# First full raw-semaphore kernel for the gated WKV mixer plus top-8 mixture of experts: staged weights, startup buffers overlaid on late weight columns, five hand-ordered engine programs

A Trainium2 kernel in raw Bass, reviewed for correctness before it was run.

## The reference

~~~python
import numpy as np
import jax
import jax.numpy as jnp
def _softmax(x, axis=-1):
    return jax.nn.softmax(x, axis=axis)
def _gelu(x):
    return jax.nn.gelu(x, approximate=True)
def _silu(x):
    return jax.nn.silu(x)
def _sigmoid(x):
    return jax.nn.sigmoid(x)
def _layernorm(x, axis=-1, eps=1e-05):
    m = jnp.mean(x, axis=axis, keepdims=True)
    v = jnp.var(x, axis=axis, keepdims=True)
    return (x - m) / jnp.sqrt(v + eps)
def _scatter_add(tgt, idx, src, axis=0):
    return tgt.at[idx].add(src)
def _segment_sum(src, seg, n):
    return jax.ops.segment_sum(src, seg, n)
kernel_name = 'mk_flamingo_gated_d1_seqx_r8_988d96'
def setup_inputs(seed: int=0):
    np.random.seed(seed)
    _w = jnp.asarray
    def _rec_inputs():
        import jax
        import jax.numpy as jnp
        _rk = jax.random.key(seed)
        x = 0.000341 + 1 * jax.random.normal(jax.random.fold_in(_rk, 1), (16, 128, 256), jnp.float32)
        _lenS = 128 - jax.random.randint(jax.random.fold_in(_rk, 7), (16,), 0, max(1, 128 // 4) + 1, jnp.int32)
        _lenS2 = 128 - jax.random.randint(jax.random.fold_in(_rk, 8), (16,), 0, max(1, 128 // 4) + 1, jnp.int32)
        _ctx_2048P = jax.random.normal(jax.random.fold_in(_rk, 11), (16, 16, 256), jnp.float32)
        _ctx_2048c = jax.random.dirichlet(jax.random.fold_in(_rk, 511), 0.3 * jnp.ones((16,), jnp.float32), (16, 128))
        _ctx_2048t = jnp.einsum('bsk,bkd->bsd', _ctx_2048c, _ctx_2048P)
        _ctx_2048t = _ctx_2048t * jax.lax.rsqrt(jnp.mean(jnp.square(_ctx_2048t)) + 1e-12) * 0.953939
        ctx_2048 = -1.47943e-05 + 1.00017 * (_ctx_2048t + 0.3 * jax.random.normal(jax.random.fold_in(_rk, 611), (16, 128, 256), jnp.float32))
        _g = jax.random.normal(jax.random.fold_in(_rk, 9001), (2, 1), jnp.float32)
        _g = jnp.sign(_g) * jnp.maximum(jnp.abs(_g), 1.0) + (_g == 0) * 1.0
        g_xattn = _g[0]
        g_ffn = _g[1]
        return (x, ctx_2048, g_xattn, g_ffn)
    x, ctx_2048, g_xattn, g_ffn = _rec_inputs()
    def _L0_xattn_setup():
        import jax, jax.numpy as jnp
        import numpy as np
        def _wkv(time_decay, time_first, k, v):
            w = -jnp.exp(time_decay)
            u = time_first
            B, T, C = k.shape
            aa = jnp.zeros((B, C), dtype=k.dtype)
            bb = jnp.zeros((B, C), dtype=k.dtype)
            pp = jnp.full((B, C), -1e+38, dtype=k.dtype)
            def step(carry, kv_t):
                aa, bb, pp = carry
                kt, vt = kv_t
                ww = u + kt
                q = jnp.maximum(pp, ww)
                e1 = jnp.exp(pp - q)
                e2 = jnp.exp(ww - q)
                y_t = (e1 * aa + e2 * vt) / (e1 * bb + e2)
                ww2 = pp + w
                q2 = jnp.maximum(ww2, kt)
                e1b = jnp.exp(ww2 - q2)
                e2b = jnp.exp(kt - q2)
                new_carry = (e1b * aa + e2b * vt, e1b * bb + e2b, q2)
                return (new_carry, y_t)
            ks = jnp.transpose(k, (1, 0, 2))
            vs = jnp.transpose(v, (1, 0, 2))
            _, ys = jax.lax.scan(step, (aa, bb, pp), (ks, vs))
            return jnp.transpose(ys, (1, 0, 2))
        key = jax.random.key(seed)
        k1, k2, k3, k4 = jax.random.split(key, 4)
        B, T, C = (8, 128, 256)
        return {'batch_size': B, 'seq_len': T, 'embedding_dim': C, 'time_decay': jax.random.normal(k1, (C,), dtype=jnp.float32), 'time_first': jax.random.normal(k2, (C,), dtype=jnp.float32), 'k': jax.random.normal(k3, (B, T, C), dtype=jnp.float32), 'v': jax.random.normal(k4, (B, T, C), dtype=jnp.float32)}
    _L0_xattn_all = _L0_xattn_setup()
    _L0_xattn_in = {k: v for k, v in _L0_xattn_all.items() if k in ('time_decay', 'time_first')}
    del _L0_xattn_all
    def _L0_ffn_setup():
        import jax
        import jax.numpy as jnp
        import numpy as np
        NUM_EXPERTS = 32
        HIDDEN = 256
        INTER = 96
        TOP_K = 8
        TAU = 0.05
        BATCH, SEQ = (2, 128)
        key = jax.random.key(seed)
        k1, k2, k3, k4 = jax.random.split(key, 4)
        return {'hidden_states': jax.random.normal(k1, (BATCH, SEQ, HIDDEN), dtype=jnp.float32), 'gate_weight': jax.random.normal(k2, (NUM_EXPERTS, HIDDEN), dtype=jnp.float32) * 0.02, 'gate_up_proj': jax.random.normal(k3, (NUM_EXPERTS, 2 * INTER, HIDDEN), dtype=jnp.float32) * 0.02, 'down_proj': jax.random.normal(k4, (NUM_EXPERTS, HIDDEN, INTER), dtype=jnp.float32) * 0.02, 'layer_alpha': jnp.array(1.0, dtype=jnp.float32)}
    _L0_ffn_all = _L0_ffn_setup()
    _L0_ffn_in = {k: v for k, v in _L0_ffn_all.items() if k in ('gate_weight', 'gate_up_proj', 'down_proj', 'layer_alpha')}
    del _L0_ffn_all
    return {'x': x, 'ctx_2048': ctx_2048, 'g_xattn': g_xattn, 'g_ffn': g_ffn, 'L0_xattn_time_decay': _L0_xattn_in['time_decay'], 'L0_xattn_time_first': _L0_xattn_in['time_first'], 'L0_ffn_gate_weight': _L0_ffn_in['gate_weight'], 'L0_ffn_gate_up_proj': _L0_ffn_in['gate_up_proj'], 'L0_ffn_down_proj': _L0_ffn_in['down_proj'], 'L0_ffn_layer_alpha': _L0_ffn_in['layer_alpha']}
def reference(x, ctx_2048, g_xattn, g_ffn, L0_xattn_time_decay, L0_xattn_time_first, L0_ffn_gate_weight, L0_ffn_gate_up_proj, L0_ffn_down_proj, L0_ffn_layer_alpha):
    import jax
    import jax.numpy as jnp
    def _L0_xattn_ref(batch_size, seq_len, embedding_dim, time_decay, time_first, k, v):
        import jax, jax.numpy as jnp
        import numpy as np
        def _wkv(time_decay, time_first, k, v):
            w = -jnp.exp(time_decay)
            u = time_first
            B, T, C = k.shape
            aa = jnp.zeros((B, C), dtype=k.dtype)
            bb = jnp.zeros((B, C), dtype=k.dtype)
            pp = jnp.full((B, C), -1e+38, dtype=k.dtype)
            def step(carry, kv_t):
                aa, bb, pp = carry
                kt, vt = kv_t
                ww = u + kt
                q = jnp.maximum(pp, ww)
                e1 = jnp.exp(pp - q)
                e2 = jnp.exp(ww - q)
                y_t = (e1 * aa + e2 * vt) / (e1 * bb + e2)
                ww2 = pp + w
                q2 = jnp.maximum(ww2, kt)
                e1b = jnp.exp(ww2 - q2)
                e2b = jnp.exp(kt - q2)
                new_carry = (e1b * aa + e2b * vt, e1b * bb + e2b, q2)
                return (new_carry, y_t)
            ks = jnp.transpose(k, (1, 0, 2))
            vs = jnp.transpose(v, (1, 0, 2))
            _, ys = jax.lax.scan(step, (aa, bb, pp), (ks, vs))
            return jnp.transpose(ys, (1, 0, 2))
        assert seq_len <= 128
        return _wkv(time_decay, time_first, k, v)
    def _L0_ffn_ref(hidden_states, gate_weight, gate_up_proj, down_proj, layer_alpha):
        import jax
        import jax.numpy as jnp
        import numpy as np
        NUM_EXPERTS = 32
        HIDDEN = 256
        INTER = 96
        TOP_K = 8
        TAU = 0.05
        BATCH, SEQ = (2, 128)
        B, S, H = hidden_states.shape
        x = hidden_states.reshape(-1, H)
        T = x.shape[0]
        logits = x @ gate_weight.T
        probs = jax.nn.softmax(logits.astype(jnp.float32), axis=-1).astype(logits.dtype)
        topv, topi = jax.lax.top_k(probs, TOP_K)
        topv = topv / jnp.clip(topv.sum(axis=-1, keepdims=True), 1e-12)
        scaled = topv * layer_alpha.astype(topv.dtype)
        active = scaled >= TAU
        empty = ~jnp.any(active, axis=-1)
        fallback = jnp.arange(TOP_K)[None, :] == jnp.argmax(scaled, axis=-1)[:, None]
        active = active | empty[:, None] & fallback
        routing_weights = topv * active.astype(topv.dtype)
        routing_weights = routing_weights / jnp.clip(routing_weights.sum(axis=-1, keepdims=True), 1e-12)
        combine = jnp.zeros((T, NUM_EXPERTS), dtype=x.dtype)
        combine = combine.at[jnp.arange(T)[:, None], topi].add(routing_weights)
        def expert_step(acc, xs):
            w_gu, w_d, c_e = xs
            gu = x @ w_gu.T
            g, u = jnp.split(gu, 2, axis=-1)
            h = jax.nn.silu(g) * u
            acc = acc + h @ w_d.T * c_e[:, None]
            return (acc, None)
        out, _ = jax.lax.scan(expert_step, jnp.zeros_like(x), (gate_up_proj, down_proj, combine.T))
        return out.reshape(B, S, H)
    x = x + jnp.tanh(g_xattn[0]) * _L0_xattn_ref(16, 128, 256, L0_xattn_time_decay, L0_xattn_time_first, _layernorm(x, axis=-1), ctx_2048)
    x = x + jnp.tanh(g_ffn[0]) * _L0_ffn_ref(_layernorm(x, axis=-1), L0_ffn_gate_weight, L0_ffn_gate_up_proj, L0_ffn_down_proj, L0_ffn_layer_alpha)
    return x
_drawn_inputs = setup_inputs
def setup_inputs(seed=0):
    import zlib
    import numpy as np
    out = dict(_drawn_inputs(seed))
    spreads = {}
    factors = {'L0_ffn_gate_weight': 8.0, 'L0_ffn_gate_up_proj': 8.0, 'L0_ffn_down_proj': 8.0}
    for name, (base, spread) in spreads.items():
        noise = np.random.default_rng([zlib.crc32(name.encode()), seed]).standard_normal(out[name].shape)
        drawn = base * np.exp(spread * noise) if base else spread * noise
        out[name] = jnp.asarray(drawn.astype(out[name].dtype))
    for name, factor in factors.items():
        out[name] = (out[name] * factor).astype(out[name].dtype)
    return out
~~~

## The kernel

A first version; none has passed the check yet.

The kernel keeps all 24 expert weight blocks in SBUF as fp16 high and low halves and streams 96 units (4 token groups × 24 blocks) through gate/up, spread and down matmuls. The WKV scan, layer norms and routing of the next token group run one batch row per step inside that stream. The first four batches are done at once in "wide" buffers that sit in the second half of `w_hi` and `w_lo` until those columns are needed. All ordering uses counting semaphores: credits remove negative wait values, and `Chain` links order dependent Vector instructions.

~~~python
from contextlib import ExitStack
import concourse.bass as bass
from concourse import mybir
F32 = mybir.dt.float32
F16 = mybir.dt.float16
BF16 = mybir.dt.bfloat16
ALU = mybir.AluOpType
ACT = mybir.ActivationFunctionType
AX = mybir.AxisListType.X
P = 128
B, T, C = 16, 128, 256
KH = C // P
NTOK = B * T
BG = 4
GTOK = BG * T
NG = B // BG
NE, TOPK, INTER = 32, 8, 96
TAU = 0.05
NJ = NE * INTER // P
WT_COLS = 2 * KH * P + C
UPS = 6
SPG = NJ // UPS
NSTEP = NG * SPG
EPS = 1e-5
NEG = -1e38
WSCALE = 64.0
XSCALE = 256.0
GU_UNSCALE = 1.0 / (WSCALE * XSCALE)
CREDIT = 3
HEAD_LINKS, TAIL_LINKS = 14, 27
class Chain:
    def __init__(self, eng, sem, base):
        self.eng, self.sem, self.base, self.n = eng, sem, base, 0
    def link(self, ins):
        self.n += 1
        ins.then_inc(self.sem, 1)
        self.eng.wait_ge(self.sem, self.base + self.n)
def rwkv_moe_kernel(nc, x, xt, ctx, params, gate_wt, weights, out):
    with ExitStack() as st:
        def sb(name, shape, dt):
            return st.enter_context(nc.sbuf_tensor(name, shape, dt))
        def sem(name):
            return st.enter_context(nc.semaphore(name))
        w_hi = sb("w_hi", [P, NJ * WT_COLS], F16)
        w_lo = sb("w_lo", [P, NJ * WT_COLS], F16)
        w_stage = sb("w_stage", [P, 3, WT_COLS], F32)
        x_nat = sb("x_nat", [P, B, C], F32)
        xT = sb("xT", [P, KH, NTOK], F32)
        ctxT = sb("ctxT", [P, KH, NTOK], F32)
        xn_hi = sb("xn_hi", [P, KH, NTOK], F16)
        xn_lo = sb("xn_lo", [P, KH, NTOK], F16)
        combT = sb("combT", [3 * NE, NTOK], BF16)
        expert_of = sb("expert_of", [3 * NE, NE, INTER], BF16)
        hidden = sb("hidden", [P, 3, GTOK], F32)
        h_hi = sb("h_hi", [P, 3, GTOK], F16)
        h_lo = sb("h_lo", [P, 3, GTOK], F16)
        par = sb("par", [P, 8], F32)
        gate_w = sb("gate_w", [P, KH, NE], F32)
        ident = sb("ident", [P, P], F32)
        ident16 = sb("ident16", [P, P], BF16)
        zeros16 = sb("zeros16", [P, P], F16)
        ones32 = sb("ones32", [P, NE], F32)
        decay = sb("decay", [P, KH], F32)
        tg = sb("tg", [P, 4], F32)
        halfpow = sb("halfpow", [P, BG], F32)
        class Work:
            pass
        def make_work(nb, take, tag):
            w = Work()
            w.nb, w.S = nb, KH * nb
            S = w.S
            w.k = take([P, S, T + 1])
            w.pp = take([P, S, T + 1])
            w.dec = take([P, S, T + 1])
            w.kv = take([P, S, T + 1])
            w.aa = take([P, S, T + 1])
            w.bb = take([P, S, T + 1])
            w.e12 = take([P, 2 * S, T])
            w.e34 = sb(f"e34{tag}", [P, 2 * S, T + 1], F32)[:]
            w.t2 = sb(f"t2{tag}", [P, S, T], F32)[:]
            w.xn = x_nat[:, 0:BG, :] if nb == BG else sb(f"xn{tag}", [P, 1, C], F32)[:]
            w.x2 = None if nb == BG else sb(f"x2{tag}", [P, S, T], F32)[:]
            w.xf = w.e12 if nb == BG else sb(f"xf{tag}", [P, S, T], F32)[:]
            for name, cols in (("st", 6), ("mv", 2), ("ve", 1), ("rs", 1), ("nt", 1), ("st2", 6), ("mv2", 2),
                               ("ve2", 1), ("rs2", 1), ("nt2", 1), ("lg", NE), ("v8", 8), ("nmx", 1), ("E", NE), ("e8", 8),
                               ("left", NE), ("s8", 1), ("r8", 1), ("vn", NE), ("act", NE), ("mem", NE),
                               ("any", 1), ("tgt", 1), ("eq", NE), ("cs", NE), ("wg", NE), ("ws", 1), ("rw", 1),
                               ("c", NE), ("res", NE)):
                setattr_(w, name, sb(name + tag, [P, nb, cols], F32)[:])
            w.c3 = sb(f"c3{tag}", [P, nb, 3, NE], BF16)[:]
            return w
        def setattr_(w, name, value):
            w.__dict__[name] = value
        late = {0: [w_hi, NJ // 2 * WT_COLS], 1: [w_lo, NJ // 2 * WT_COLS]}
        def take_late(shape):
            n = shape[1] * shape[2]
            for key in (0, 1):
                buf, at = late[key]
                if at + 2 * n <= NJ * WT_COLS:
                    late[key][1] = at + 2 * n
                    return buf[:, at:at + 2 * n].bitcast(F32).rearrange("p (s t) -> p s t", s=shape[1])
            raise ValueError("the startup's buffers don't fit")
        counter = [0]
        def take_own(shape):
            counter[0] += 1
            return sb(f"work{counter[0]}", shape, F32)[:]
        wide = make_work(BG, take_late, "_w")
        one = make_work(1, take_own, "_1")
        ps_gu = st.enter_context(nc.psum_tensor("ps_gu", [P, 2, 2, GTOK], F32))
        ps_acc = st.enter_context(nc.psum_tensor("ps_acc", [P, KH, GTOK], F32))
        ps_cb = st.enter_context(nc.psum_tensor("ps_cb", [P, GTOK], F32))
        ps_misc = st.enter_context(nc.psum_tensor("ps_misc", [P, GTOK], F32))
        gu_flat = ps_gu[:].rearrange("p a b n -> p (a b n)")
        wide.ps_kT = gu_flat[:, 0:KH * GTOK].rearrange("p (s t) -> p s t", t=T)
        wide.ps_nat = gu_flat[:, KH * GTOK:2 * KH * GTOK].rearrange("p (b c) -> p b c", c=C)
        wide.ps_xnT = wide.ps_kT
        wide.ps_lg = ps_cb[:, 0:BG * NE].rearrange("p (b e) -> p b e", e=NE)
        wide.ps_cT = ps_misc[:].bitcast(BF16)[0:3 * NE, 0:BG * T].rearrange("p (b t) -> p b t", t=T)
        one.ps_kT = ps_misc[:, C:2 * C].rearrange("p (s t) -> p s t", t=T)
        one.ps_nat = ps_misc[:, 0:C].rearrange("p (b c) -> p b c", c=C)
        one.ps_xnT = ps_misc[:, 0:C].rearrange("p (s t) -> p s t", t=T)
        one.ps_lg = ps_misc[:, 0:NE].rearrange("p (b e) -> p b e", e=NE)
        one.ps_cT = ps_misc[:].bitcast(BF16)[0:3 * NE, 0:T].rearrange("p (b t) -> p b t", t=T)
        x0_loaded = sem("x0_loaded")
        xrest_loaded = sem("xrest_loaded")
        w_loaded = [sem(f"w_loaded{i}") for i in range(3)]
        passed = sem("passed")
        consts_ready = sem("consts_ready")
        pool_step = sem("pool_step")
        pads_ready = sem("pads_ready")
        decay_exp = sem("decay_exp")
        wh_ready = sem("wh_ready")
        ws_ready = sem("ws_ready")
        w_ready = sem("w_ready")
        head_step = sem("head_step")
        var1_ready, rs1_ready, xn1_ready = sem("var1_ready"), sem("rs1_ready"), sem("xn1_ready")
        kT_ready, k_ready = sem("kT_ready"), sem("k_ready")
        d34_ready, d12_ready, e34_ready, e12_ready = (sem(n) for n in ("d34_ready", "d12_ready", "e34_ready", "e12_ready"))
        kv_ready, t2_ready, x2_ready = sem("kv_ready"), sem("t2_ready"), sem("x2_ready")
        x2_stored = sem("x2_stored")
        tail_step = sem("tail_step")
        nat_ready, var2_ready, rs2_ready, xn2_ready = (sem(n) for n in ("nat_ready", "var2_ready", "rs2_ready", "xn2_ready"))
        xnT_ready, xf_ready, xh_ready, xl_ready = (sem(n) for n in ("xnT_ready", "xf_ready", "xh_ready", "xl_ready"))
        lg_ready, nmx_ready, exp_ready, c3_ready = (sem(n) for n in ("lg_ready", "nmx_ready", "exp_ready", "c3_ready"))
        lg_taken = sem("lg_taken")
        cT_ready, comb_ready = sem("cT_ready"), sem("comb_ready")
        gu_done = sem("gu_done")
        cb_done = sem("cb_done")
        silu_ready = sem("silu_ready")
        prod_ready = sem("prod_ready")
        h_ready = sem("h_ready")
        hh_ready = sem("hh_ready")
        hl_ready = sem("hl_ready")
        down_done = sem("down_done")
        evac_ready = sem("evac_ready")
        out_done = sem("out_done")
        block = st.enter_context(nc.Block())
        def lone_wait(eng):
            eng.sem_inc(passed, 1)
        @block.sync
        def _(sp):
            for j in range(NJ):
                if j >= 3:
                    sp.wait_ge(w_ready, j - 2)
                sp.dma_start(w_stage[:, j % 3, :], weights[j]).then_inc(w_loaded[j % 3], 16)
                if j == 2:
                    for g in range(1, NG):
                        sp.dma_start(x_nat[:, BG * g:BG * g + BG, :],
                                     x[BG * g:BG * g + BG].rearrange("b t c -> t b c")).then_inc(xrest_loaded, 16)
                        sp.dma_start(xT[:, :, bass.ts(g, GTOK)], xt[g]).then_inc(xrest_loaded, 16)
                        sp.dma_start(ctxT[:, :, bass.ts(g, GTOK)], ctx[g]).then_inc(xrest_loaded, 16)
            for g in range(NG):
                sp.wait_ge(evac_ready, g + 1)
                sp.dma_start(out[g], xT[:, :, bass.ts(g, GTOK)]).then_inc(out_done, 16)
            sp.wait_ge(out_done, 16 * NG)
        def weight_high(act, j, slot, arrivals):
            act.wait_ge(w_loaded[slot], 16 * arrivals)
            nc.scalar.activation(w_hi[:, bass.ds(j * WT_COLS, WT_COLS)], w_stage[:, slot, :], ACT.Copy,
                                 scale=WSCALE).then_inc(wh_ready, 1)
        def head_act_k(act, w, ci):
            act.wait_ge(kT_ready, ci + 1)
            act.wait_ge(d34_ready, ci)
            nc.scalar.copy(w.k[:, :, 1:], w.ps_kT).then_inc(k_ready, 1)
        def head_act_exp(act, w, ci):
            act.wait_ge(d34_ready, ci + 1)
            nc.scalar.activation(w.e34[:, :, 1:], w.e34[:, :, 1:], ACT.Exp).then_inc(e34_ready, 1)
            act.wait_ge(d12_ready, ci + 1)
            nc.scalar.activation(w.e12, w.e12, ACT.Exp).then_inc(e12_ready, 1)
        def tail_act_x(act, w, b, ci):
            act.wait_ge(xnT_ready, ci + 1)
            act.wait_ge(xl_ready, ci)
            nc.scalar.activation(w.xf[:, 0:w.S, :], w.ps_xnT, ACT.Copy, scale=XSCALE).then_inc(xf_ready, 1)
            act.wait_ge(xf_ready, ci + 1)
            for kh in range(KH):
                last = nc.scalar.copy(xn_hi[:, kh, bass.ds(b * T, w.nb * T)],
                                      w.xf[:, kh * w.nb:(kh + 1) * w.nb, :].rearrange("p s t -> p (s t)"))
            last.then_inc(xh_ready, 1)
        def tail_act_exp(act, w, ci):
            act.wait_ge(nmx_ready, ci + 1)
            for i in range(w.nb):
                last = nc.scalar.activation(w.E[:, i, :], w.lg[:, i, :], ACT.Exp, bias=w.nmx[:, i, :])
            last.then_inc(exp_ready, 1)
        def tail_act_comb(act, w, b, ci):
            act.wait_ge(cT_ready, ci + 1)
            nc.scalar.copy(combT[:, bass.ds(b * T, w.nb * T)], w.ps_cT.rearrange("p b t -> p (b t)")).then_inc(comb_ready, 1)
        def unit_act_silu(act, n, s):
            act.wait_ge(gu_done, n + 1)
            act.wait_ge(hl_ready, n - 2 + CREDIT)
            nc.scalar.activation(hidden[:, s % 3, :], ps_gu[:, s % 2, 0, :], ACT.Silu,
                                 scale=GU_UNSCALE).then_inc(silu_ready, 1)
        def unit_act_high(act, n, s):
            act.wait_ge(h_ready, n + 1 + CREDIT)
            act.wait_ge(down_done, n - 2 + CREDIT)
            nc.scalar.copy(h_hi[:, s % 3, :], hidden[:, s % 3, :]).then_inc(hh_ready, 1)
        @block.scalar
        def _(act):
            act.dma_start(par[:], params).then_inc(x0_loaded, 16)
            act.dma_start(x_nat[:, 0:BG, :], x[0:BG].rearrange("b t c -> t b c")).then_inc(x0_loaded, 16)
            act.dma_start(xT[:, :, 0:GTOK], xt[0]).then_inc(x0_loaded, 16)
            act.dma_start(ctxT[:, :, 0:GTOK], ctx[0]).then_inc(x0_loaded, 16)
            act.dma_start(gate_w[:], gate_wt).then_inc(x0_loaded, 16)
            act.wait_ge(x0_loaded, 5 * 16)
            nc.scalar.activation(decay[:], par[:, 0:2], ACT.Exp)
            nc.scalar.activation(tg[:, 0:2], par[:, 4:6], ACT.Tanh).then_inc(decay_exp, 1)
            for j in range(3):
                weight_high(act, j, j % 3, j // 3 + 1)
            head_act_k(act, wide, 0)
            head_act_exp(act, wide, 0)
            for j in range(3, UPS):
                weight_high(act, j, j % 3, j // 3 + 1)
            tail_act_x(act, wide, 0, 0)
            tail_act_exp(act, wide, 0)
            tail_act_comb(act, wide, 0, 0)
            head_act_k(act, one, 1)
            head_act_exp(act, one, 1)
            def step(t, prep, tail, head):
                b = t + BG
                ci = t + 1
                for s in range(UPS):
                    n = UPS * t + s
                    unit_act_silu(act, n, s)
                    if prep:
                        weight_high(act, (t + 1) * UPS + s, s % 3, (t + 1) * 2 + s // 3 + 1)
                    unit_act_high(act, n, s)
                    if tail and s == 1:
                        tail_act_x(act, one, b, ci)
                    if tail and s == 2:
                        tail_act_exp(act, one, ci)
                    if head and s == 3:
                        head_act_k(act, one, ci + 1)
                    if head and s == 4:
                        head_act_exp(act, one, ci + 1)
                    if tail and s == 3:
                        tail_act_comb(act, one, b, ci)
            with act.Fori(0, SPG - 1) as t:
                step(t, True, True, True)
            with act.Fori(SPG - 1, NSTEP - SPG - 1) as t:
                step(t, False, True, True)
            step(NSTEP - SPG - 1, False, True, False)
            with act.Fori(NSTEP - SPG, NSTEP) as t:
                step(t, False, False, False)
        def weight_low(pool, j, slot, arrivals):
            pool.wait_ge(w_loaded[slot], 16 * arrivals)
            pool.wait_ge(wh_ready, j + 1)
            lone_wait(pool)
            nc.gpsimd.tensor_scalar(w_stage[:, slot, :], w_stage[:, slot, :], WSCALE, None, ALU.mult).then_inc(ws_ready, 1)
            pool.wait_ge(ws_ready, j + 1)
            lone_wait(pool)
            col = bass.ds(j * WT_COLS, WT_COLS)
            nc.gpsimd.tensor_tensor(w_lo[:, col], w_stage[:, slot, :], w_hi[:, col], ALU.subtract).then_inc(w_ready, 1)
        def rsqrt_pool(pool, ve, rs, ready, done, ci):
            pool.wait_ge(ready, ci + 1)
            nc.gpsimd.tensor_tensor(rs, ve, halfpow[:, 0:ve.shape[1]].unsqueeze(2), ALU.pow).then_inc(done, 1)
        def head_pool_v(pool, w, b, ci):
            S = w.S
            v = ctxT[:, :, bass.ds(b * T, w.nb * T)]
            pool.wait_ge(e34_ready, ci + 1)
            lone_wait(pool)
            for kh in range(KH):
                vk = v[:, kh, :].rearrange("p (s t) -> p s t", t=T)
                seg = slice(kh * w.nb, (kh + 1) * w.nb)
                last = nc.gpsimd.tensor_tensor(w.kv[:, seg, 1:], w.e34[:, S + seg.start:S + seg.stop, 1:], vk, ALU.mult)
            last.then_inc(kv_ready, 1)
            pool.wait_ge(e12_ready, ci + 1)
            lone_wait(pool)
            for kh in range(KH):
                vk = v[:, kh, :].rearrange("p (s t) -> p s t", t=T)
                seg = slice(kh * w.nb, (kh + 1) * w.nb)
                last = nc.gpsimd.tensor_tensor(w.t2[:, seg, :], w.e12[:, S + seg.start:S + seg.stop, :], vk, ALU.mult)
            last.then_inc(t2_ready, 1)
        def head_pool_store(pool, w, b, ci):
            pool.wait_ge(x2_ready, ci + 1)
            lone_wait(pool)
            nc.gpsimd.tensor_copy(xT[:, :, bass.ds(b * T, T)], w.x2).then_inc(x2_stored, 1)
        def tail_pool_x(pool, w, b, ci):
            pool.wait_ge(xh_ready, ci + 1)
            lone_wait(pool)
            for kh in range(KH):
                col = bass.ds(b * T, w.nb * T)
                last = nc.gpsimd.tensor_tensor(xn_lo[:, kh, col],
                                               w.xf[:, kh * w.nb:(kh + 1) * w.nb, :].rearrange("p s t -> p (s t)"),
                                               xn_hi[:, kh, col], ALU.subtract)
            last.then_inc(xl_ready, 1)
        def unit_pool_low(pool, n, s):
            pool.wait_ge(hh_ready, n + 1)
            nc.gpsimd.tensor_tensor(h_lo[:, s % 3, :], hidden[:, s % 3, :], h_hi[:, s % 3, :],
                                    ALU.subtract).then_inc(hl_ready, 1)
        @block.gpsimd
        def _(pool):
            pool.sem_inc(hl_ready, CREDIT)
            nc.gpsimd.memset(halfpow[:], -0.5)
            nc.gpsimd.memset(ident[:], 0.0)
            nc.gpsimd.memset(ident16[:], 0.0)
            nc.gpsimd.memset(zeros16[:], 0.0)
            nc.gpsimd.memset(ones32[:], 1.0)
            nc.gpsimd.memset(expert_of[:], 0.0).then_inc(pool_step, 1)
            pool.wait_ge(pool_step, 1)
            for m in (ident, ident16):
                last = nc.gpsimd.affine_select(out=m[:], in_=m[:], compare_op=ALU.not_equal, fill=1.0, base=0,
                                               pattern=[[-1, P]], channel_multiplier=1)
            last.then_inc(consts_ready, 1)
            for part in range(3):
                nc.gpsimd.affine_select(out=expert_of[:], in_=expert_of[:], compare_op=ALU.not_equal,
                                        fill=GU_UNSCALE, base=-part * NE, pattern=[[-1, NE], [0, INTER]],
                                        channel_multiplier=1).then_inc(pool_step, 1)
                pool.wait_ge(pool_step, part + 2)
            pool.sem_inc(consts_ready, 1)
            rsqrt_pool(pool, wide.ve, wide.rs, var1_ready, rs1_ready, 0)
            for j in range(3):
                weight_low(pool, j, j % 3, j // 3 + 1)
            head_pool_v(pool, wide, 0, 0)
            rsqrt_pool(pool, wide.ve2, wide.rs2, var2_ready, rs2_ready, 0)
            for j in range(3, UPS):
                weight_low(pool, j, j % 3, j // 3 + 1)
            tail_pool_x(pool, wide, 0, 0)
            rsqrt_pool(pool, one.ve, one.rs, var1_ready, rs1_ready, 1)
            head_pool_v(pool, one, BG, 1)
            def step(t, prep, tail, head):
                b = t + BG
                ci = t + 1
                for s in range(UPS):
                    n = UPS * t + s
                    unit_pool_low(pool, n, s)
                    if prep:
                        weight_low(pool, (t + 1) * UPS + s, s % 3, (t + 1) * 2 + s // 3 + 1)
                    if tail and s == 0:
                        head_pool_store(pool, one, b, ci)
                        rsqrt_pool(pool, one.ve2, one.rs2, var2_ready, rs2_ready, ci)
                    if tail and s == 1:
                        tail_pool_x(pool, one, b, ci)
                    if head and s == 1:
                        rsqrt_pool(pool, one.ve, one.rs, var1_ready, rs1_ready, ci + 1)
                    if head and s == 4:
                        head_pool_v(pool, one, b + 1, ci + 1)
            with pool.Fori(0, SPG - 1) as t:
                step(t, True, True, True)
            with pool.Fori(SPG - 1, NSTEP - SPG - 1) as t:
                step(t, False, True, True)
            step(NSTEP - SPG - 1, False, True, False)
            with pool.Fori(NSTEP - SPG, NSTEP) as t:
                step(t, False, False, False)
        def stats(ch, src, w, st_, mv, ve, ready):
            for i in range(w.nb):
                last = nc.vector.bn_stats(st_[:, i, :], src(i))
            ch.link(last)
            lone_wait(ch.eng)
            for i in range(w.nb):
                last = nc.vector.bn_aggr(mv[:, i, :], st_[:, i, :])
            ch.link(last)
            nc.vector.tensor_scalar(ve, mv[:, :, 1:2], EPS, None, ALU.add).then_inc(ready, 1)
        def normalise(dve, ch, src, dst, w, mv, ve, rs, nt, pooled, ci, done):
            dve.wait_ge(pooled, ci + 1)
            ch.link(nc.vector.tensor_tensor(nt, ve, rs, ALU.mult))
            ch.link(nc.vector.tensor_tensor(nt, nt, rs, ALU.mult))
            ch.link(nc.vector.tensor_scalar(nt, nt, -0.5, 1.5, ALU.mult, ALU.add))
            ch.link(nc.vector.tensor_tensor(rs, nt, rs, ALU.mult))
            for i in range(w.nb):
                last = nc.vector.tensor_scalar(dst(i), src(i), mv[:, i, 0:1], rs[:, i, :], ALU.subtract, ALU.mult)
            last.then_inc(done, 1)
        def head_chain(dve, ci):
            return Chain(dve, head_step, HEAD_LINKS * ci)
        def tail_chain(dve, ci):
            return Chain(dve, tail_step, TAIL_LINKS * ci)
        def head_dve_stats(dve, ch, w, b, ci):
            stats(ch, lambda i: x_nat[:, b + i, :] if isinstance(b, int) else x_nat[:, bass.ds(b, 1), :].rearrange("p a c -> p (a c)"),
                  w, w.st, w.mv, w.ve, var1_ready)
        def head_dve_norm(dve, ch, w, b, ci):
            dve.wait_ge(kT_ready, ci)
            normalise(dve, ch, lambda i: x_nat[:, b + i, :] if isinstance(b, int) else x_nat[:, bass.ds(b, 1), :].rearrange("p a c -> p (a c)"),
                      lambda i: w.xn[:, i, :], w, w.mv, w.ve, w.rs, w.nt, rs1_ready, ci, xn1_ready)
        def head_dve_max(dve, ch, w, ci):
            S, nb = w.S, w.nb
            dve.wait_ge(k_ready, ci + 1)
            ch.link(nc.vector.tensor_tensor_scan(w.pp.rearrange("p s t -> p (s t)"), w.dec.rearrange("p s t -> p (s t)"),
                                                 w.k.rearrange("p s t -> p (s t)"), NEG, ALU.add, ALU.max))
            key, before, after = w.k[:, :, 1:], w.pp[:, :, 0:T], w.pp[:, :, 1:]
            dve.wait_ge(e12_ready, ci)
            for kh in range(KH):
                seg = slice(kh * nb, (kh + 1) * nb)
                nc.vector.scalar_tensor_tensor(w.e34[:, seg, 1:], before[:, seg, :], decay[:, kh:kh + 1],
                                               after[:, seg, :], ALU.add, ALU.subtract)
            nc.vector.tensor_tensor(w.e34[:, S:, 1:], key, after, ALU.subtract).then_inc(d34_ready, 1)
            for kh in range(KH):
                seg = slice(kh * nb, (kh + 1) * nb)
                last = nc.vector.scalar_tensor_tensor(w.e12[:, S + seg.start:S + seg.stop, :], key[:, seg, :],
                                                      par[:, 2 + kh:3 + kh], before[:, seg, :], ALU.add, ALU.subtract)
            ch.link(last)
            ch.link(nc.vector.tensor_scalar(w.e12[:, 0:S, :], w.e12[:, S:, :], -1.0, 0.0, ALU.mult, ALU.min))
            nc.vector.tensor_scalar(w.e12[:, S:, :], w.e12[:, S:, :], 0.0, None, ALU.min).then_inc(d12_ready, 1)
        def head_dve_scan(dve, ch, w, ci):
            flat = lambda a: a.rearrange("p s t -> p (s t)")
            dve.wait_ge(e34_ready, ci + 1)
            nc.vector.tensor_tensor_scan(flat(w.bb), flat(w.e34[:, 0:w.S, :]), flat(w.e34[:, w.S:, :]), 0.0,
                                         ALU.mult, ALU.add)
            dve.wait_ge(kv_ready, ci + 1)
            ch.link(nc.vector.tensor_tensor_scan(flat(w.aa), flat(w.e34[:, 0:w.S, :]), flat(w.kv), 0.0,
                                                 ALU.mult, ALU.add))
        def head_dve_out(dve, ch, w, b, ci):
            dve.wait_ge(e12_ready, ci + 1)
            S = w.S
            e1, e2 = w.e12[:, 0:S, :], w.e12[:, S:, :]
            den, num = w.bb[:, :, 0:T], w.aa[:, :, 0:T]
            nc.vector.tensor_tensor(den, den, e1, ALU.mult)
            ch.link(nc.vector.tensor_tensor(num, num, e1, ALU.mult))
            nc.vector.tensor_tensor(den, den, e2, ALU.add)
            dve.wait_ge(t2_ready, ci + 1)
            ch.link(nc.vector.tensor_tensor(num, num, w.t2, ALU.add))
            ch.link(nc.vector.reciprocal(den, den))
            ch.link(nc.vector.tensor_tensor(num, num, den, ALU.mult))
            if w.x2 is not None:
                dve.wait_ge(nat_ready, ci)
                dve.wait_ge(x2_stored, ci - 1)
            for kh in range(KH):
                v = xT[:, kh, bass.ds(b * T, w.nb * T)].rearrange("p (s t) -> p s t", t=T)
                dst = v if w.x2 is None else w.x2[:, kh * w.nb:(kh + 1) * w.nb, :]
                last = nc.vector.scalar_tensor_tensor(dst, num[:, kh * w.nb:(kh + 1) * w.nb, :], tg[:, 0:1], v,
                                                      ALU.mult, ALU.add)
            last.then_inc(x2_ready, 1)
            assert ch.n <= HEAD_LINKS, ch.n
            if ch.n < HEAD_LINKS:
                dve.sem_inc(head_step, HEAD_LINKS - ch.n)
        def tail_dve_stats(dve, ch, w, ci):
            dve.wait_ge(nat_ready, ci + 1)
            stats(ch, lambda i: w.ps_nat[:, i, :], w, w.st2, w.mv2, w.ve2, var2_ready)
        def tail_dve_norm(dve, ch, w, ci):
            dve.wait_ge(xnT_ready, ci)
            dst = (lambda i: w.t2.rearrange("p s t -> p (s t)")[:, i * C:(i + 1) * C])
            normalise(dve, ch, lambda i: w.ps_nat[:, i, :], dst, w, w.mv2, w.ve2, w.rs2, w.nt2, rs2_ready, ci, xn2_ready)
        def tail_dve_logits(dve, ch, w, ci):
            dve.wait_ge(lg_ready, ci + 1)
            nc.vector.tensor_scalar(w.lg, w.ps_lg, 1.0 / XSCALE, None, ALU.mult).then_inc(lg_taken, 1)
            dve.wait_ge(lg_taken, ci + 1)
            lone_wait(dve)
            for i in range(w.nb):
                last = nc.vector.max(w.v8[:, i, :], w.lg[:, i, :])
            ch.link(last)
            nc.vector.tensor_scalar(w.nmx, w.v8[:, :, 0:1], -1.0, None, ALU.mult).then_inc(nmx_ready, 1)
        def tail_dve_route(dve, ch, w, ci):
            nbs = range(w.nb)
            dve.wait_ge(exp_ready, ci + 1)
            lone_wait(dve)
            for i in nbs:
                last = nc.vector.max(w.e8[:, i, :], w.E[:, i, :])
            ch.link(last)
            lone_wait(dve)
            for i in nbs:
                last = nc.vector.match_replace(w.left[:, i, :], w.e8[:, i, :], w.E[:, i, :], -1.0)
            nc.vector.reduce_sum(w.s8, w.e8, AX)
            ch.link(nc.vector.tensor_scalar(w.tgt, w.e8[:, :, 0:1], tg[:, 2:3], None, ALU.mult))
            nc.vector.tensor_scalar(w.mem, w.left, 0.0, None, ALU.is_lt)
            ch.link(nc.vector.scalar_tensor_tensor(w.tgt, w.e8[:, :, 7:8], tg[:, 3:4], w.tgt, ALU.mult, ALU.add))
            ch.link(nc.vector.reciprocal(w.r8, w.s8))
            for i in nbs:
                last = nc.vector.tensor_scalar(w.vn[:, i, :], w.E[:, i, :], w.r8[:, i, :], None, ALU.mult)
            ch.link(last)
            ch.link(nc.vector.tensor_scalar(w.act, w.vn, par[:, 6:7], TAU, ALU.mult, ALU.is_ge))
            nc.vector.tensor_tensor(w.act, w.act, w.mem, ALU.mult)
            for i in nbs:
                last = nc.vector.scalar_tensor_tensor(w.eq[:, i, :], w.E[:, i, :], w.tgt[:, i, :], w.mem[:, i, :],
                                                      ALU.is_equal, ALU.mult)
            ch.link(last)
            nc.vector.reduce_max(w.any, w.act, AX)
            for i in nbs:
                last = nc.vector.tensor_tensor_scan(w.cs[:, i, :], ones32[:], w.eq[:, i, :], 0.0, ALU.mult, ALU.add)
            ch.link(last)
            ch.link(nc.vector.scalar_tensor_tensor(w.eq, w.cs, 1.0, w.eq, ALU.is_equal, ALU.mult))
            ch.link(nc.vector.tensor_scalar(w.any, w.any, -1.0, 1.0, ALU.mult, ALU.add))
            for i in nbs:
                last = nc.vector.scalar_tensor_tensor(w.act[:, i, :], w.eq[:, i, :], w.any[:, i, :], w.act[:, i, :],
                                                      ALU.mult, ALU.max)
            ch.link(last)
            ch.link(nc.vector.tensor_tensor(w.wg, w.vn, w.act, ALU.mult))
            ch.link(nc.vector.reduce_sum(w.ws, w.wg, AX))
            ch.link(nc.vector.tensor_scalar(w.ws, w.ws, 1e-12, None, ALU.max))
            ch.link(nc.vector.reciprocal(w.rw, w.ws))
            for i in nbs:
                last = nc.vector.tensor_scalar(w.c[:, i, :], w.wg[:, i, :], w.rw[:, i, :], None, ALU.mult)
            ch.link(last)
            dve.wait_ge(cT_ready, ci)
            ch.link(nc.vector.tensor_copy(w.c3[:, :, 0, :], w.c))
            ch.link(nc.vector.tensor_tensor(w.res, w.c, w.c3[:, :, 0, :], ALU.subtract))
            ch.link(nc.vector.tensor_copy(w.c3[:, :, 1, :], w.res))
            nc.vector.tensor_tensor(w.c3[:, :, 2, :], w.res, w.c3[:, :, 1, :], ALU.subtract).then_inc(c3_ready, 1)
            assert ch.n <= TAIL_LINKS, ch.n
            if ch.n < TAIL_LINKS:
                dve.sem_inc(tail_step, TAIL_LINKS - ch.n)
        def unit_dve(dve, n, s):
            dve.wait_ge(silu_ready, n + 1)
            nc.vector.tensor_tensor(hidden[:, s % 3, :], hidden[:, s % 3, :], ps_gu[:, s % 2, 1, :],
                                    ALU.mult).then_inc(prod_ready, 1)
            dve.wait_ge(prod_ready, n + 1 + CREDIT)
            dve.wait_ge(cb_done, n + 1)
            nc.vector.tensor_tensor(hidden[:, s % 3, :], hidden[:, s % 3, :], ps_cb[:], ALU.mult).then_inc(h_ready, 1)
        def evacuate(dve, g):
            dve.wait_ge(down_done, NJ * (g + 1) + CREDIT)
            if not (isinstance(g, int) and g == 0):
                dve.wait_ge(x2_stored, BG * g)
            for m in range(KH):
                v = xT[:, m, bass.ts(g, GTOK)]
                last = nc.vector.scalar_tensor_tensor(v, ps_acc[:, m, :], tg[:, 1:2], v, ALU.mult, ALU.add)
            last.then_inc(evac_ready, 1)
        @block.vector
        def _(dve):
            dve.sem_inc(prod_ready, CREDIT)
            dve.sem_inc(h_ready, CREDIT)
            for w in (wide, one):
                nc.vector.memset(w.k[:, :, 0:1], NEG)
                nc.vector.memset(w.kv[:, :, 0:1], 0.0)
                nc.vector.memset(w.e34[:, :, 0:1], 0.0)
            nc.vector.memset(one.dec, 0.0)
            nc.vector.memset(wide.dec, 0.0).then_inc(pads_ready, 1)
            dve.wait_ge(decay_exp, 1)
            dve.wait_ge(pads_ready, 1)
            nc.vector.tensor_scalar(tg[:, 1:2], tg[:, 1:2], 1.0 / WSCALE, None, ALU.mult)
            nc.vector.tensor_scalar(tg[:, 2:3], par[:, 6:7], 0.0, None, ALU.is_ge)
            nc.vector.tensor_scalar(tg[:, 3:4], par[:, 6:7], 0.0, None, ALU.is_lt)
            nc.vector.tensor_scalar(decay[:], decay[:], -1.0, None, ALU.mult).then_inc(pads_ready, 1)
            dve.wait_ge(pads_ready, 2)
            for w in (wide, one):
                for kh in range(KH):
                    seg = w.dec[:, kh * w.nb:(kh + 1) * w.nb, :]
                    last = nc.vector.tensor_scalar(seg, seg, decay[:, kh:kh + 1], None, ALU.add)
            last.then_inc(pads_ready, 1)
            dve.wait_ge(pads_ready, 3)
            for w in (wide, one):
                last = nc.vector.memset(w.dec[:, :, 0:1], 2 * NEG)
            last.then_inc(pads_ready, 1)
            dve.wait_ge(pads_ready, 4)
            ch = head_chain(dve, 0)
            head_dve_stats(dve, ch, wide, 0, 0)
            head_dve_norm(dve, ch, wide, 0, 0)
            head_dve_max(dve, ch, wide, 0)
            head_dve_scan(dve, ch, wide, 0)
            head_dve_out(dve, ch, wide, 0, 0)
            ct = tail_chain(dve, 0)
            tail_dve_stats(dve, ct, wide, 0)
            dve.wait_ge(xrest_loaded, 9 * 16)
            ch = head_chain(dve, 1)
            head_dve_stats(dve, ch, one, BG, 1)
            tail_dve_norm(dve, ct, wide, 0)
            tail_dve_logits(dve, ct, wide, 0)
            tail_dve_route(dve, ct, wide, 0)
            head_dve_norm(dve, ch, one, BG, 1)
            head_dve_max(dve, ch, one, 1)
            head_dve_scan(dve, ch, one, 1)
            head_dve_out(dve, ch, one, BG, 1)
            def step(t, evac, tail, head):
                b = t + BG
                ci = t + 1
                ct, ch = tail_chain(dve, ci), head_chain(dve, ci + 1)
                for s in range(UPS):
                    unit_dve(dve, UPS * t + s, s)
                    if evac and s == 0:
                        evacuate(dve, t // SPG - 1)
                    if tail and s == 0:
                        tail_dve_stats(dve, ct, one, ci)
                    if head and s == 0:
                        head_dve_stats(dve, ch, one, b + 1, ci + 1)
                    if tail and s == 1:
                        tail_dve_norm(dve, ct, one, ci)
                    if head and s == 1:
                        head_dve_norm(dve, ch, one, b + 1, ci + 1)
                    if tail and s == 2:
                        tail_dve_logits(dve, ct, one, ci)
                    if head and s == 3:
                        head_dve_max(dve, ch, one, ci + 1)
                    if tail and s == 3:
                        tail_dve_route(dve, ct, one, ci)
                    if head and s == 4:
                        head_dve_scan(dve, ch, one, ci + 1)
                    if head and s == 5:
                        head_dve_out(dve, ch, one, b + 1, ci + 1)
            for g in range(NG - 1):
                step(SPG * g, g > 0, True, True)
                last_full = SPG * g + SPG - (g == NG - 2)
                with dve.Fori(SPG * g + 1, last_full) as t:
                    step(t, False, True, True)
            step(NSTEP - SPG - 1, False, True, False)
            step(NSTEP - SPG, True, False, False)
            with dve.Fori(NSTEP - SPG + 1, NSTEP) as t:
                step(t, False, False, False)
            evacuate(dve, NG - 1)
        def head_pe_keys(pe, w, ci):
            pe.wait_ge(xn1_ready, ci + 1)
            pe.wait_ge(lg_taken, ci)
            pe.wait_ge(k_ready, ci)
            for i in range(w.nb):
                for kh in range(KH):
                    last = nc.tensor.transpose(w.ps_kT[:, kh * w.nb + i, :], w.xn[:, i, kh * P:(kh + 1) * P], ident[:])
            last.then_inc(kT_ready, 1)
        def tail_pe_natural(pe, w, b, ci):
            pe.wait_ge(x2_ready, ci + 1)
            pe.wait_ge(comb_ready, ci)
            for i in range(w.nb):
                for kh in range(KH):
                    src = xT[:, kh, (b + i) * T:(b + i + 1) * T] if w.x2 is None else w.x2[:, kh, :]
                    last = nc.tensor.transpose(w.ps_nat[:, i, kh * P:(kh + 1) * P], src, ident[:])
            last.then_inc(nat_ready, 1)
        def tail_pe_normalised(pe, w, ci):
            pe.wait_ge(xn2_ready, ci + 1)
            nat = w.t2.rearrange("p s t -> p (s t)")
            for i in range(w.nb):
                for kh in range(KH):
                    last = nc.tensor.transpose(w.ps_xnT[:, kh * w.nb + i, :],
                                               nat[:, i * C + kh * P:i * C + (kh + 1) * P], ident[:])
            last.then_inc(xnT_ready, 1)
        def tail_pe_logits(pe, w, ci):
            pe.wait_ge(xf_ready, ci + 1)
            for i in range(w.nb):
                for kh in range(KH):
                    last = nc.tensor.matmul(w.ps_lg[:, i, :], w.xf[:, kh * w.nb + i, :], gate_w[:, kh, :],
                                            start=(kh == 0), stop=(kh == KH - 1))
            last.then_inc(lg_ready, 1)
        def tail_pe_comb(pe, w, ci, keys):
            pe.wait_ge(c3_ready, ci + 1)
            if keys:
                pe.wait_ge(k_ready, ci + 2)
            for i in range(w.nb):
                last = nc.tensor.transpose(w.ps_cT[:, i, :], w.c3[:, i, :, :].rearrange("p a e -> p (a e)"), ident16[:])
            last.then_inc(cT_ready, 1)
        def gate_up(pe, n, par_, j, g):
            pe.wait_ge(prod_ready, n - 1 + CREDIT)
            for gu in range(2):
                for kh in range(KH):
                    col = bass.ds(j * WT_COLS + (kh * 2 + gu) * P, P)
                    tok = bass.ds(g * GTOK, GTOK)
                    for i, (w, xx) in enumerate(((w_hi, xn_hi), (w_hi, xn_lo), (w_lo, xn_hi))):
                        last = nc.tensor.matmul(ps_gu[:, par_, gu, :], w[:, col], xx[:, kh, tok],
                                                start=(kh == 0 and i == 0), stop=(kh == KH - 1 and i == 2))
            last.then_inc(gu_done, 1)
        def spread(pe, n, j, g):
            pe.wait_ge(h_ready, n + CREDIT)
            nc.tensor.matmul(ps_cb[:], expert_of[:].rearrange("p e i -> p (e i)")[:, bass.ds(j * P, P)],
                             combT[:, bass.ds(g * GTOK, GTOK)], start=True, stop=True).then_inc(cb_done, 1)
        def down(pe, n, s, j, last_of_group):
            pe.wait_ge(hl_ready, n + 1 + CREDIT)
            for m in range(KH):
                col = bass.ds(j * WT_COLS + 2 * KH * P + m * P, P)
                for i, (w, h) in enumerate(((w_hi, h_hi), (w_hi, h_lo), (w_lo, h_hi))):
                    last = nc.tensor.matmul(ps_acc[:, m, :], w[:, col], h[:, s % 3, :], start=False,
                                            stop=last_of_group and i == 2, skip_group_check=True)
            last.then_inc(down_done, 1)
        def open_group(pe, g):
            if not (isinstance(g, int) and g == 0):
                pe.wait_ge(evac_ready, g)
            for m in range(KH):
                nc.tensor.matmul(ps_acc[:, m, :], zeros16[:], xn_hi[:, 0, 0:GTOK], start=True, stop=False,
                                 skip_group_check=True)
        @block.tensor
        def _(pe):
            pe.sem_inc(down_done, CREDIT)
            pe.wait_ge(consts_ready, 1)
            head_pe_keys(pe, wide, 0)
            tail_pe_natural(pe, wide, 0, 0)
            tail_pe_normalised(pe, wide, 0)
            tail_pe_logits(pe, wide, 0)
            tail_pe_comb(pe, wide, 0, False)
            pe.wait_ge(comb_ready, 1)
            head_pe_keys(pe, one, 1)
            pe.wait_ge(consts_ready, 2)
            for n in range(2):
                if n == 0:
                    pe.wait_ge(xl_ready, 1)
                    pe.wait_ge(comb_ready, 1)
                pe.wait_ge(w_ready, n + 1)
                gate_up(pe, n, n, n, 0)
                spread(pe, n, n, 0)
            def step(t, fresh, tail, head, units_left):
                b = t + BG
                ci = t + 1
                for s in range(UPS):
                    n = UPS * t + s
                    t2, s2 = (t, s + 2) if s < UPS - 2 else (t + 1, s + 2 - UPS)
                    j2 = UPS * (t2 % SPG) + s2
                    g2 = t2 // SPG
                    if s < units_left:
                        if s == UPS - 2:
                            pe.wait_ge(xl_ready, BG * g2 + 1)
                            pe.wait_ge(comb_ready, BG * g2 + 1)
                        if fresh:
                            pe.wait_ge(w_ready, n + 3)
                        gate_up(pe, n + 2, s % 2, j2, g2)
                    if tail and s == 0:
                        tail_pe_natural(pe, one, b, ci)
                    if tail and s == 1:
                        tail_pe_normalised(pe, one, ci)
                    if tail and s == 2:
                        tail_pe_logits(pe, one, ci)
                    if head and s == 2:
                        head_pe_keys(pe, one, ci + 1)
                    if tail and s == 3:
                        tail_pe_comb(pe, one, ci, head)
                    down(pe, n, s, UPS * (t % SPG) + s, s == UPS - 1)
                    if s < units_left:
                        spread(pe, n + 2, j2, g2)
            open_group(pe, 0)
            with pe.Fori(0, SPG - 1) as t:
                step(t, True, True, True, UPS)
            step(SPG - 1, False, True, True, UPS)
            for g in range(1, NG - 1):
                open_group(pe, g)
                with pe.Fori(SPG * g, SPG * (g + 1) - (g == NG - 2)) as t:
                    step(t, False, True, True, UPS)
            step(NSTEP - SPG - 1, False, True, False, UPS)
            open_group(pe, NG - 1)
            with pe.Fori(NSTEP - SPG, NSTEP - 1) as t:
                step(t, False, False, False, UPS)
            step(NSTEP - 1, False, False, False, UPS - 2)
def kernel(x, ctx_2048, g_xattn, g_ffn, L0_xattn_time_decay, L0_xattn_time_first, L0_ffn_gate_weight,
           L0_ffn_gate_up_proj, L0_ffn_down_proj, L0_ffn_layer_alpha):
    import numpy as np
    import concourse.bacc as bacc
    from concourse.bass_utils import run_bass_kernel_spmd
    def transposed(a):
        a = np.asarray(a).reshape(NG, GTOK, KH, P)
        return np.ascontiguousarray(a.transpose(0, 3, 2, 1))
    def per_channel(v):
        return np.asarray(v).reshape(KH, P).T
    def everywhere(v):
        return np.broadcast_to(np.asarray(v).reshape(1, 1), (P, 1))
    params = np.ascontiguousarray(np.concatenate(
        [per_channel(L0_xattn_time_decay), per_channel(L0_xattn_time_first), everywhere(g_xattn), everywhere(g_ffn),
         everywhere(L0_ffn_layer_alpha), everywhere(L0_ffn_layer_alpha)], axis=1))
    gate_up = np.asarray(L0_ffn_gate_up_proj).reshape(NE, 2, INTER, KH, P)
    gate_up = gate_up.transpose(1, 0, 2, 3, 4).reshape(2, NJ, P, KH, P)
    gate_up = gate_up.transpose(1, 4, 3, 0, 2).reshape(NJ, P, 2 * KH * P)
    down = np.asarray(L0_ffn_down_proj).transpose(0, 2, 1).reshape(NJ, P, C)
    weights = np.ascontiguousarray(np.concatenate([gate_up, down], axis=2))
    gate_wt = np.ascontiguousarray(np.asarray(L0_ffn_gate_weight).reshape(NE, KH, P).transpose(2, 1, 0))
    arrays = {"in_x": np.ascontiguousarray(x), "in_xt": transposed(x), "in_ctx": transposed(ctx_2048),
              "in_params": params, "in_gate": gate_wt, "in_weights": weights}
    nc = bacc.Bacc("TRN2", target_bir_lowering=False, num_devices=1)
    args = [nc.dram_tensor(name, a.shape, mybir.dt.from_np(a.dtype), kind="ExternalInput").ap()
            for name, a in arrays.items()]
    args.append(nc.dram_tensor("out_y", (NG, P, KH, GTOK), F32, kind="ExternalOutput").ap())
    rwkv_moe_kernel(nc, *args)
    r = run_bass_kernel_spmd(nc, [arrays], core_ids=[0])
    y = r.results[0]["out_y"]
    return y.transpose(0, 3, 2, 1).reshape(B, T, C)
~~~

## The check

The check is the build for the chip, then a run in the instruction-level simulator with its race detector on. The run must end, and the outputs must be finite and agree with the reference within bounds. The ways it can end:

A. it passes
B. a data race: two accesses to the same memory (SBUF, PSUM or DRAM) that nothing orders, a PSUM bank conflict among them
C. a semaphore race: a wait that different increments can meet, or an increment or clear that is not ordered with a wait and can change what the wait sees
D. deadlock or hang: instructions wait on each other for ever, whether the build finds the cycle, the simulator stops, or the run times out
E. NaN or inf turns up in an output or on the way
F. wrong values: finite, but they differ from the reference by more than the check allows
G. a read of memory that was never written or still holds another tile's data, or an access out of bounds
H. the build refuses the kernel: no space, an operand or instruction that the hardware rules do not allow, or a check of the builder such as low-precision accumulation
I. the chip stops the program with an error

## The review, before the run

**Space.** The fixed buffers take about 172.5 KB per partition, the wide set 19.5 KB and the single set 16.2 KB. That totals about 208,140 bytes plus padding, against about 212,800 usable. PSUM is 4+2+1+1 = 8 banks. `take_late` puts k, pp, dec and kv at `w_hi` columns 9216–17472, and aa, bb and e12 at `w_lo` columns 9216–17440. Both fit below 18432.

**Overlay.** The first weight write at column 9216 or above is block 12, at t=1. By then Scalar and Pool are ordered behind the whole wide head and tail through `h_ready` and `hh_ready`. Safe.

**Weights without a wait.** Step 3 runs with `fresh=False`, yet loads blocks 20–23. Pool does `weight_low(22)` before low(17), and `down(17)` waits for `hl_ready` 18+CREDIT. That covers blocks 20–22 before step 3 begins. Block 23 is read at s=3, after `down(18)` has waited for low(18), which follows `weight_low(23)`. The high halves precede these through `wh_ready`. Ordered.

**Stage slots.** `sp.wait_ge(w_ready, j - 2)` frees slot j%3 only after Pool's second read. One DMA per slot semaphore is in flight, and the arrival counts `(t+1)*2 + s//3 + 1` equal j//3+1.

**ps_misc, one bank shared by five uses.**
- natural waits for `comb_ready` ci.
- normalised waits for `xn2_ready`, after Vector's last read of `ps_nat`.
- logits waits for `xf_ready`.
- keys waits for `lg_taken`.
- comb waits for `k_ready` ci+2.

Each PE write follows the previous reader, so there is no bank conflict.

**ps_gu, ps_cb, ps_acc.** `gate_up(n)` waits for prod n-2, which implies silu n-2. `spread(n)` waits for h n-1. `open_group(g)` waits for `evac_ready`. The wide aliases in ps_gu and ps_cb are drained before `xl_ready` and `comb_ready` reach 1.

**hidden, h_hi, h_lo.** There are three slots, and s%3 equals n%3 because UPS is 6. Silu waits for low n-3; the high copy waits for down n-3.

**Single-row buffers.** x2 is protected by `nat_ready` ci and `x2_stored` ci-1. t2 is protected by `xnT_ready` and the key chain. `head_act_k` waits for `kT_ready` and d34, and the e12 instruction still reads k after d34. Scalar has already waited for the previous d12 in `head_act_exp`, so this holds.

**Counts.** Head links are 2+4+3+1+4 = 14. Tail links are 2+4+1+19 = 26, and the `sem_inc` tops them up to 27. At t=3, s=4 PE waits for `xl_ready` and `comb_ready` 5, which is wide plus four tails. `evacuate(g)` needs 4g stores, all made by then.

**Deadlock.** At a group boundary `spread(25)` waits for h of unit 24, which Vector produces before `evacuate(0)`. The order keys at s=2, then `head_act_k`, max, route, comb at s=3 has no cycle. At startup `spread(1)` waits for unit 0, which needs only `gate_up(0)` and `spread(0)`.

**Same-engine hazards.** Dependent Vector instructions are linked, separated by a linked instruction or ordered by another semaphore wait. Where only the last of a run increments, in-order completion covers the rest.

**Initialisation and numerics.** Pads of k, kv, e34 and dec are set. The lowest scan value is about -3e38, which is finite. The 64, 256 and 2^-14 scales cancel through `expert_of`, the silu scale, `tg` and, for the logits, the `1.0 / XSCALE` in `tail_dve_logits`. Three bf16 parts carry the combine weight, and hi/lo fp16 keeps about 22 bits. Weight, gate and token layouts match their indexing.

**PSUM accumulation.** A zero matmul opens each `ps_acc` bank; every down matmul uses `start=False`. The early `stop` at each step end has no hardware effect on the accumulation (the Trainium skill, PSUM page), and the group check is skipped.

**Least trust.** The build deserves the least: many register-valued waits and addresses in one loop body, symbolic `%` and `//`, Pool `pow`, and under 5 KB of SBUF spare. Next comes the unguarded step 3, which is safe only by transitivity.

Chances: A 0.63, B 0.09, C 0.05, D 0.04, E 0.02, F 0.05, G 0.02, H 0.09, I 0.01

Forecast: A

## The result

The version passed the check.

## Why

The run shows only that the version passes. The orderings below are read from the code, and every broken variant named here is not run.

**Weights without a wait.** `step(SPG - 1, False, True, True, UPS)` skips `pe.wait_ge(w_ready, n + 3)`, yet reads blocks 20 to 23. `gate_up` of unit n+2 follows `down` of unit n-1, which waits on `hl_ready` for that unit's low half. Pool runs `weight_low` of block n+4 before that low half. At n=18, block 20 is needed and 22 is done, so two blocks are spare. By this route a lookahead of five units would not be covered: at n=18 it would need block 23.

**Overlay.** The wide buffers start at column 12 × 768 = 9216, where block 12 begins. `weight_high` first writes that block at t=1. By then Scalar has passed `act.wait_ge(h_ready, n + 1 + CREDIT)` for unit 5. That is behind Vector's whole wide phase, which itself waited for the PE logits through `lg_ready`. Starting the overlay at block 2 or lower would let `head_act_k` write the wide keys over a weight block already loaded.

**ps_misc.** One bank serves keys, natural, normalised, logits and combine. In the steps from t=1 to t=10, each PE write waits for the previous reader:
- keys on `lg_taken`
- natural on `comb_ready`
- normalised on `xn2_ready`
- logits on `xf_ready`
- combine on `k_ready`

In the steps, `c3_ready` already implies `pe.wait_ge(k_ready, ci + 2)`: Vector runs `head_dve_max`, which waits for the same `k_ready` count, before `tail_dve_route` raises `c3_ready`. The explicit wait states that Scalar has finished reading `ps_kT`.

This dependence also fixes an order on Scalar. At s=3, `head_act_k` stands before `tail_act_comb`. With the two swapped, Scalar would wait in `tail_act_comb` for `cT_ready`. Vector would stand in `head_dve_max` waiting for `k_ready`, which only the later `head_act_k` raises, so PE would never get `c3_ready` for the combine transposes. That is a deadlock.

**Counts.** A head chain makes exactly 14 links. A tail chain makes 26, and `dve.sem_inc(tail_step, TAIL_LINKS - ch.n)` adds the 27th. Without that line, the next chain's first link would raise the semaphore to 27 and wait for 28, and Vector would hang. The slot counts agree because UPS = 6 is a multiple of 3, so s%3 equals both n%3 and j%3.

**Accumulation.** `open_group` starts each `ps_acc` bank with a zero matmul, and every down matmul has `start=False`. `pe.wait_ge(evac_ready, g)` keeps the next group's clear behind the evacuation. `start=True` on a down matmul would restart the sum and drop what had been added before it.

**In-place residual.** `evacuate` waits `x2_stored` for 4g stores. The wide group makes none, and each later group makes four, so group g's residual is complete before it is updated.

**Numbers.** The scan's lowest value is about -3e38, inside fp32. The pads of `e34` and `kv` are zero, so the flattened scans restart at each row. The factors 64 and 256 cancel through the silu scale, `expert_of`, `tg` and, for the logits, the `1.0 / XSCALE` in `tail_dve_logits`.

**Not settled.** The pass does not show which waits are necessary, how wide the error margin is, or how close the routing comes to the 0.05 threshold on other data. It does not show what `lone_wait` contributes, since nothing waits on `passed`.

## On a chip

Not run on a chip. The Trainium skill's "VectorE: DVE Perf Modes" page warns that dense semaphore increments from several engines can deadlock trn2, and this code puts completion increments on many instructions of all four compute engines. Its "ScalarE: Activation LUTs" page measures `exp` up to 165 ULP off, so a token near the routing threshold in `ALU.is_ge` could choose differently; nothing shown measures that.

## The review in hindsight

The forecast was right. The step that decided it was working the unguarded weight reads through with unit numbers: "`down(17)` waits for `hl_ready` 18+CREDIT. That covers blocks 20–22 before step 3 begins." `fresh=False` looks like a missing wait. Pool's program order, `unit_pool_low` then `weight_low` one step ahead, together with the `hl_ready` wait in `down`, closes it.

Recounting the links as 14 and 26 plus the top-up, and listing a guard for each writer of `ps_misc`, closed the next two places.

Two points are thin. "`spread(1)` waits for unit 0, which needs only `gate_up(0)` and `spread(0)`" is true of the PE work placed right there. On Vector, however, unit 0 also stands behind the wide routing and the whole second head. Those depend on earlier PE work such as `head_pe_keys(pe, one, 1)`, and that was not traced in the text.

The review also stated case by case that the skipped wait is safe. It did not give the general margin, block n+4 done when n+2 is needed, which shows how much longer a lookahead this one route would cover.

The build was named as deserving least trust, and it gave no trouble.

## What to carry to other kernels

When a loop leaves out a semaphore wait, write the indices on both sides: what the consumer needs at trip n, and what its last real wait proves the producer finished. The difference is the margin.

For one PSUM bank with several uses, list every writer and name the wait that follows the previous reader. Then check that each waiting engine's program order places what it must produce before what it waits for.

For counted chains, total the increments per trip and compare them with the base of the next.
